# A change to a kernel

A Trainium2 kernel in raw Bass. Each change is traced through the code before it is run; then its result is given, and at the end why.

## The inputs

From the reference program:

~~~python
kernel_name = 'mk_decoder_preln_d1_seqx_r8_1c11e7'
~~~

The reference program's inputs, by name, type and shape:

~~~text
x: float32 [16, 256, 128]
ctx_1024: float32 [16, 1601, 128]
L0_attn_Wqkv: float32 [8, 24]
L0_attn_bqkv: float32 [24]
L0_attn_Wr: float32 [128, 128]
L0_attn_br: float32 [128]
L0_xattn_W: float32 [128, 128]
L0_xattn_b: float32 [128]
L0_ffn_gate_w: float32 [8, 128]
L0_ffn_gate_bias: float32 [8]
L0_ffn_w1: float32 [8, 256, 128]
L0_ffn_w2: float32 [8, 128, 256]
L0_ffn_w3: float32 [8, 256, 128]
L0_ffn_sw1: float32 [256, 128]
L0_ffn_sw2: float32 [128, 256]
L0_ffn_sw3: float32 [256, 128]
~~~

## The kernel

This version passes the check below. Parts that the changes do not touch are left out, as marked.

~~~python
from contextlib import ExitStack
import numpy as np
import concourse.bass as bass
from concourse import mybir
ALU = mybir.AluOpType
ACT = mybir.ActivationFunctionType
AX = mybir.AxisListType
F32 = mybir.dt.float32
F32R = mybir.dt.float32r
BF16 = mybir.dt.bfloat16
U32 = mybir.dt.uint32
P = 128
B, S, D = 16, 256, 128
T = S // P
NT = B * T
H = 16
HE = D // H
HA = 2
HG = H // HA
NG = 4
M = 1601
MB = M // P
MR = M - MB * P
MF = MB * P
NB = MB + 1
H0 = 7 * P
MF3 = H0 + 512
TAIL = M - MF3
HW = (H0, M - H0)
E = 8
INTER = 256
GT = 4
GN = GT * P
NGR = NT // GT
NE = E + 1
WS = NE * 2 * INTER // B
EPS = 1e-5
SCALE = float(1.0 / np.sqrt(np.float32(HE)))
NEG = -1.0e30
QROWS = 48
KROWS = 51
C_ID, C_MASK, C_U, C_ONE, C_CNT, C_BV, C_BR, C_BIAS, C_GB, C_IOTA, C_END = 0, 128, 256, 384, 512, 544, 672, 800, 804, 812, 820
def decoder_kernel(nc, x, ctx, ctxT, consts, wq, wk, wv, wr, wx, gate, w13, w2, out):
    with ExitStack() as stack:
        def sb(name, shape, dt=F32):
            return stack.enter_context(nc.sbuf_tensor(name, shape, dt))
        def sem(name):
            return stack.enter_context(nc.semaphore(name))
        ps = stack.enter_context(nc.psum_tensor("banks", [P, 8, 512], F32))
        dq = nc.dram_tensor("stack_parts", [2, HA, 3, P // HA, S], BF16).ap()
        cst = sb("cst", [P, C_END])
        ident_bf = sb("ident_bf", [P, P], BF16)
        mask_bf = sb("mask_bf", [P, NG, P], BF16)
        half = sb("half", [P, 2 * T])
        wq_sb, wk_sb, wv_sb = sb("wq_sb", [P, P]), sb("wk_sb", [P, P]), sb("wv_sb", [P, P])
        wr_sb, wx_sb = sb("wr_sb", [P, P]), sb("wx_sb", [P, P])
        gate_sb = sb("gate_sb", [P, E])
        w13_raw = sb("w13_raw", [P, WS])
        w13_hi = sb("w13_hi", [P, NE, 2 * INTER], F32R)
# ... lines 60 to 73 left out
        rstd2 = sb("rstd2", [P, 2, T])
        qk = sb("qk", [P, 2, S])
        qk_r = sb("qk_r", [P, 2, S])
        parts = sb("parts", [P, 3, 2, S], BF16)
        qst, kst = sb("qst", [P, HG, S], BF16), sb("kst", [P, HG, S], BF16)
# ... lines 79 to 82 left out
        emc = sb("emc", [P, T, H])
        mT = sb("mT", [H, S])
        mT_r = sb("mT_r", [H, S])
        mparts = sb("mparts", [H, 3, S], BF16)
        sv = sb("sv", [P, T, D])
        emsv = sb("emsv", [P, T, D])
# ... lines 89 to 100 left out
        info = sb("info", [P, NB, D])
        xprob = [sb(f"xprob{n}", [P, 7 * P]) for n in range(2)]
        xprobT = [sb(f"xprobT{n}", [P, 7, P]) for n in range(2)]
        xmax, xsum, xc, xcs, xw, xdiff = (sb(n, [P, 2 * T]) for n in ("xmax", "xsum", "xc", "xcs", "xw", "xdiff"))
        xmin, xden, xrec = (sb(n, [P, T]) for n in ("xmin", "xden", "xrec"))
        s = {n: sem(n) for n in (
            "consts_in", "weights_in", "x_first_in", "x_in", "const_done", "w13_in", "w13_raw_done", "w13_step",
            "ln1_stats", "ln1_aggr", "ln1_eps", "ln1_rstd", "xn1_done", "xb_done",
            "xn1T_ps", "xn1T_sb", "qk_ps", "v_ps", "qk_sb", "v_done",
            "split_step", "parts_done", "parts_out", "stack0_in", "stack1_in",
            "sv_ps", "sv_sb", "alpha_ps", "alpha_max", "max_clip", "negm_done", "mT_ps", "mT_sb",
            "msplit_step", "mrows0_in", "mrows1_in", "em_done", "emc_done", "emsv_done",
            "gamma_ps", "p_exp", "p_masked", "pv_ps", "oT_sb",
            "o_ps", "den_done", "rden_done", "num_done", "on_done", "onT_ps", "onT_sb", "wr_ps", "x2_done",
            "ln2_stats", "ln2_aggr", "ln2_eps", "ln2_rstd", "xn2_done", "xn2T_ps", "xn2T_sb", "q2_ps", "q2_sb", "q2_hi_done", "q2_lo_done",
            "infoT_in", "info_hi_done", "info_lo_done", "info_in",
            "xs_ps", "xmax_done", "xexp_done", "xt_ps", "xt_act", "xt_dve", "xpv_ps", "xrec_done", "x3_done",
            "half_done", "w2_in", "w13_hi_done", "w13_lo_done", "xt_sb", "xmin_done", "xdiff_done", "xc_done", "xw_step", "xden_done", "xw_done", "out_done")}
        def apart(eng, name, value):
            eng.wait_ge(s[name], value)
            eng.sem_inc(passed[eng.engine], 1)
        passed = {e.engine: sem(f"passed_{n}") for n, e in (("dve", nc.vector), ("pool", nc.gpsimd), ("sp", nc.sync))}
        def flat(b0, n):
            return ps[:].rearrange("p b n -> p (b n)")[:, b0 * 512:b0 * 512 + n]
        xn3 = xprob[0][:, 0:GN].rearrange("p (t d) -> p t d", t=GT)
        xn3T = xprob[1][:, 0:GN]
# ... lines 127 to 138 left out
        def shared_pass(step):
            def run(eng):
                step(-1, False, True, False)
                step(0, True, True, False)
                with eng.Fori(1, NGR - 1) as g:
                    step(g, True, True, True)
                step(NGR - 1, True, False, True)
            return run
        def routed_pass(eng, group):
            group(0, False)
            with eng.Fori(1, NGR) as g:
                group(g, True)
        def moe_pe(pe):
# ... lines 152 to 155 left out
            pe.wait_ge(s["oT_sb"], 2 * B)
            pe.wait_ge(s["p_exp"], 12 * B)
            def up(u, g, e, later):
                for z in range(2):
                    if later:
                        pe.wait_ge(s["h_done"], 2 * u - 1 + z)
                    for half_w in range(2):
                        w = slice(half_w * INTER + z * P, half_w * INTER + (z + 1) * P)
                        for n, (a, b) in enumerate(((w13_hi, x3_hi), (w13_lo, x3_hi), (w13_hi, x3_lo))):
                            mm = pe.matmul(ps[:, 2 * z + half_w, :], lhsT=a[:, e, w], rhs=b[:, bass.ds(g * GN, GN)],
                                           start=(n == 0), stop=(n == 2))
                    mm.then_inc(s["up_ps"], 1)
            def down(u, e, n):
                pe.wait_ge(s["h_done"], 2 * u + 2)
                for t in range(GT):
                    for z in range(2):
                        mm = pe.matmul(ps[:, 6 + n, t * D:(t + 1) * D], lhsT=h[n][z][:, t * P:(t + 1) * P], rhs=w2_sb[:, e, z, :],
                                       start=(z == 0), stop=(z == 1))
                mm.then_inc(s["y_ps"], 1)
            def step(g, new, nxt, later):
                f = g + 1
                if new:
# ... lines 178 to 199 left out
            def group(g, later):
                for e in range(E):
                    r = E * g + e
                    up(NGR + r, g, e, True)
                    if e == 0 and later or e >= 3:
                        pe.wait_ge(s["acc_done"], GT * (r - 2))
                    elif later:
                        pe.wait_ge(s["acc_done"], GT * (r - 2))
                    elif e == 1:
                        pe.wait_ge(s["shared_done"], NGR)
                    if e or later:
                        down(NGR + r - 1, (e - 1) % E, (e - 1) % 2)
# ... lines 212 to 214 left out
        def moe_act(act):
            def silu(u, later):
                for z in range(2):
                    act.wait_ge(s["up_ps"], 2 * u + z + 1)
                    if later:
                        act.wait_ge(s["h_done"], 2 * u - 1 + z)
                    act.activation(sil[z], ps[:, 2 * z, :], ACT.Silu).then_inc(s["silu_done"], 1)
            def step(g, new, nxt, later):
                f = g + 1
                if new:
                    silu(g, later)
                if nxt:
                    act.wait_ge(s["xn3T_ps"], f + 1)
                    if new:
                        act.wait_ge(s["lg_ps"], f)
                        act.wait_ge(s["x3_lo_done"], f)
                    act.copy(xn3T, ps[:, 4, :]).then_inc(s["xn3T_sb"], 1)
                    act.copy(x3_hi[:, bass.ds(f * GN, GN)], ps[:, 4, :]).then_inc(s["xn3T_sb"], 1)
            act.wait_ge(s["pv_ps"], NG * B)
            act.wait_ge(s["xt_ps"], 8 * B)
            shared_pass(step)(act)
            act.wait_ge(s["route"], 2)
            act.activation(ex[:], biased[:], ACT.Exp).then_inc(s["ex_done"], 1)
            def group(g, later):
                for e in range(E):
                    silu(NGR + E * g + e, True)
            routed_pass(act, group)
        def moe_dve(dve):
            dve.wait_ge(s["xt_ps"], 8 * B)
            apart(dve, "x3_done", 4 * B)
            def hidden(u, n, read):
                if read is not None:
                    dve.wait_ge(s["y_ps"], read)
                for z in range(2):
                    dve.wait_ge(s["silu_done"], 2 * u + z + 1)
                    dve.tensor_tensor(h[n][z], ps[:, 2 * z + 1, :], sil[z], ALU.mult).then_inc(s["h_done"], 1)
            def step(g, new, nxt, later):
                f = g + 1
                if new:
# ... lines 254 to 262 left out
                if nxt:
# ... lines 264 to 266 left out
                    for t in range(GT):
                        dve.tensor_scalar(xn3[:, t:t + 1, :], xall[:, bass.ds(GT * f + t, 1), :], mv3[:, t, 0:1], rstd3[:, 1, t:t + 1],
                                          ALU.subtract, ALU.mult).then_inc(s["xn3_done"], 1)
                if new:
                    dve.wait_ge(s["y_ps"], g + 1)
# ... lines 272 to 279 left out
            def route(ins):
                ins.then_inc(s["route"], 1)
                dve.wait_ge(s["route"], next(count))
            def wide(v):
                return v[:].unsqueeze(2).to_broadcast([P, NT, E])
            def by_expert(c0):
                return cst[:, c0:c0 + E].unsqueeze(1).to_broadcast([P, NT, E])
            dve.wait_ge(s["lg_sb"], NGR)
            route(dve.tensor_reduce(lmax[:], logit[:], AX.X, ALU.max))
            dve.tensor_tensor(biased[:], logit[:], wide(lmax), ALU.subtract).then_inc(s["route"], 1)
            next(count)
            dve.wait_ge(s["ex_done"], 1)
# ... lines 292 to 305 left out
            def add(g, e):
                r = E * g + e
                dve.wait_ge(s["y_ps"], NGR + r + 1)
                for t in range(GT):
                    xt = xall[:, bass.ds(GT * g + t, 1), :]
                    dve.scalar_tensor_tensor(xt, ps[:, 6 + e % 2, t * D:(t + 1) * D].unsqueeze(1), comb_g[:, t, e:e + 1], xt,
                                             ALU.mult, ALU.add).then_inc(s["acc_done"], 1)
# ... lines 313 to 335 left out
        def moe_pool(pool):
            def step(g, new, nxt, later):
                f = g + 1
                if nxt:
                    apart(pool, "ln3_aggr", GT * f + GT)
                    pool.tensor_scalar(rstd3[:, 0, :], mv3[:, :, 1], EPS, None, ALU.add).then_inc(s["ln3_eps"], 1)
                    pool.wait_ge(s["ln3_eps"], f + 1)
                    pool.tensor_tensor(rstd3[:, 1, :], rstd3[:, 0, :], half[:], ALU.pow).then_inc(s["ln3_rstd"], 1)
                    pool.wait_ge(s["xn3T_sb"], 2 * f + 2)
                    cols = bass.ds(f * GN, GN)
                    pool.tensor_tensor(x3_lo[:, cols], xn3T, x3_hi[:].bitcast(F32)[:, cols], ALU.subtract
                                       ).then_inc(s["x3_lo_done"], 1)
            shared_pass(step)(pool)
        block = stack.enter_context(nc.Block())
        def batches(step):
            def run(eng):
                step(-1, True, False, False, False)
                step(0, True, True, False, False)
                step(1, True, True, True, False)
                with eng.Fori(2, B - 1) as i:
                    step(i, True, True, True, True)
                step(B - 1, False, True, True, True)
                step(B, False, False, True, True)
                step(B + 1, False, False, False, True)
            return run
        KINDS = (2, 0, 1)
        KEY_BANKS = (5, 6, 3, 4)
        UNITS = [(t, hf) for t in range(T) for hf in range(2)]
        @block.sync
        def _(sp):
            xt = x.rearrange("b (t p) d -> p (b t) d", p=P)
            sp.dma_start(xall[:, 0:2 * T, :], xt[:, 0:2 * T, :]).then_inc(s["x_first_in"], 16)
            sp.dma_start(cst[:], consts).then_inc(s["consts_in"], 16)
            for dst, src in ((wq_sb, wq), (wk_sb, wk), (wv_sb, wv), (wr_sb, wr), (wx_sb, wx), (gate_sb, gate)):
                sp.dma_start(dst[:], src).then_inc(s["weights_in"], 16)
            sp.dma_start(infoT[:], ctxT[0]).then_inc(s["infoT_in"], 16)
            sp.dma_start(xall[:, 2 * T:NT, :], xt[:, 2 * T:NT, :]).then_inc(s["x_in"], 16)
            sp.dma_start(w2_sb[:], w2).then_inc(s["w2_in"], 16)
            def step(i, nxt, new, old, crs):
                j, k, f = i - 1, i - 2, i + 1
                if old and crs:
                    apart(sp, "info_hi_done", 3 * j)
                    apart(sp, "info_lo_done", 2 * j)
                    sp.dma_start(infoT[:], ctxT[bass.ds(j, 1)].rearrange("o d m -> (o d) m")).then_inc(s["infoT_in"], 16)
                if new:
                    if old:
                        apart(sp, "w13_lo_done", i)
                    sp.dma_start(w13_raw[:], w13[bass.ds(i, 1)].rearrange("o p n -> (o p) n")).then_inc(s["w13_in"], 16)
                    apart(sp, "msplit_step", 4 * i + 4)
                    for a in range(HA):
                        for c in range(3):
                            sp.dma_start(qst[64 * a + QROWS + c:64 * a + QROWS + c + 1], mparts[a * HG:(a + 1) * HG, c, :]
                                         ).then_inc(s[f"mrows{a}_in"], 16)
                if nxt:
                    apart(sp, "split_step", 4 * i + 8)
                    for z in range(2):
                        for a in range(HA):
                            sp.dma_start(dq[z, a].rearrange("c p t -> p c t"), parts[64 * a:64 * a + 64, :, z, :]
                                         ).then_inc(s["parts_out"], 16)
                    apart(sp, "parts_out", 64 * i + 128)
                if old:
                    if crs:
                        apart(sp, "xpv_ps", 4 * j)
                    sp.dma_start(info[:, 0:MB, :], ctx[bass.ds(j, 1), 0:MF, :].rearrange("o (m p) d -> p (o m) d", p=P)
                                 ).then_inc(s["info_in"], 16)
                    sp.dma_start(info[0:MR, MB, :], ctx[bass.ds(j, 1), MF:M, :].rearrange("o p d -> (o p) d")
                                 ).then_inc(s["info_in"], 16)
                if nxt:
                    rows = dq.rearrange("z a c (e g) t -> z a (c e) (g t)", e=HE)
                    for a in range(HA):
                        if new:
                            apart(sp, "gamma_ps", 12 * i + 6 * a + 6)
                        r = 64 * a
                        for n in (3, 2, 1):
                            sp.dma_start(qst[r:r + n * HE].rearrange("r g t -> r (g t)"), rows[0, a, 0:n * HE]
                                         ).then_inc(s[f"stack{a}_in"], 16)
                            for m in range(n):
                                sp.dma_start(kst[r + m * HE:r + (m + 1) * HE].rearrange("r g t -> r (g t)"),
                                             rows[1, a, (3 - n) * HE:(4 - n) * HE]).then_inc(s[f"stack{a}_in"], 16)
                            r += n * HE
            batches(step)(sp)
            out_tiles = out.rearrange("b (t p) d -> p (b t) d", p=P)
            with sp.Fori(0, NGR) as g:
                apart(sp, "acc_done", GT * E * g + GT * E)
                sp.dma_start(out_tiles[:, bass.ds(GT * g, GT), :], xall[:, bass.ds(GT * g, GT), :]).then_inc(s["out_done"], 16)
            sp.wait_ge(s["out_done"], 16 * NGR)
        @block.tensor
        def _(pe):
            pe.wait_ge(s["consts_in"], 16)
            pe.wait_ge(s["weights_in"], 16 * 6)
            pe.wait_ge(s["const_done"], 3)
            def step(i, nxt, new, old, crs):
                j, k, f = i - 1, i - 2, i + 1
                def alpha(u0, u1):
                    if not new:
                        return
                    for u in range(u0, u1):
                        n, kind = u // 3, u % 3
                        a, g0 = n // 2, 4 * (n % 2)
                        r = slice(64 * a, 64 * a + QROWS)
                        if u % 6 == 0:
                            pe.wait_ge(s[f"stack{a}_in"], 16 * 9 * i + 16 * 9)
                        if u == 0:
                            if old:
                                pe.wait_ge(s["p_exp"], 12 * i)
                        if u >= 2:
                            pe.wait_ge(s["alpha_max"], 12 * i + u - 1)
                        bank = ps[:, 5 + u % 2, :]
                        if kind == 0:
                            for c in range(4):
                                pe.matmul(bank[:, c * P:(c + 1) * P], lhsT=qst[r, g0 + c, 0:P], rhs=kst[r, g0 + c, 0:P],
                                          start=(c == 0), stop=False, skip_group_check=True)
                            mm = pe.matmul(bank, lhsT=ident_bf[:], rhs=mask_bf[:].rearrange("p a b -> p (a b)"),
                                           start=False, stop=True, skip_group_check=True)
                        else:
                            for c in range(2):
                                g = g0 + 2 * (kind - 1) + c
                                pe.matmul(bank[:, c * S:(c + 1) * S], lhsT=qst[r, g, P:S], rhs=kst[r, g, :],
                                          start=(c == 0), stop=False, skip_group_check=True)
                            mm = pe.matmul(bank.rearrange("p (c n) -> p c n", c=2)[:, :, P:S], lhsT=ident_bf[:],
                                           rhs=mask_bf[:, 0:2, :], start=False, stop=True, skip_group_check=True)
                        mm.then_inc(s["alpha_ps"], 1)
                def cross_scores(u):
                    if not crs:
                        return
                    t, hf = UNITS[u]
                    if u == 0:
# ... lines 463 to 477 left out
                def halves(u):
                    blocks = range(0, 7) if UNITS[u][1] == 0 else range(7, NB)
                    return blocks, (blocks[0:4], blocks[4:])
# ... lines 481 to 514 left out
                def gamma(n):
# ... lines 516 to 519 left out
                    for z, kind in enumerate(KINDS):
                        v = 3 * n + z
                        if v % 6 == 0:
                            pe.wait_ge(s[f"mrows{a}_in"], 48 * i + 48)
                        if v >= 4:
                            pe.wait_ge(s["p_exp"], 12 * i + v - 3)
                        if kind < 2:
                            for c in range(2):
# ... lines 528 to 530 left out
                        else:
                            for c in range(4):
                                mm = pe.matmul(ps[:, KEY_BANKS[v % 4], c * P:(c + 1) * P], lhsT=kst[r, g0 + c, P:S],
                                               rhs=qst[r, g0 + c, P:S], start=True, stop=True)
                        mm.then_inc(s["gamma_ps"], 1)
                def values(n):
                    if not new:
# ... lines 538 to 554 left out
                if old:
                    pe.wait_ge(s["oT_sb"], 2 * j + 2)
                    if not new:
                        pe.wait_ge(s["p_exp"], 12 * i)
                if new:
                    for t in range(T):
# ... lines 561 to 613 left out
                if new:
                    pe.wait_ge(s["negm_done"], i + 1)
                    if nxt:
                        pe.wait_ge(s["qk_sb"], 2 * f + 2)
                    for t in range(T):
                        mm = pe.transpose(ps[0:H, 7, t * P:(t + 1) * P], negm[:, t, :], ident)
# ... lines 620 to 646 left out
        def _(act):
            act.wait_ge(s["consts_in"], 16)
            def step(i, nxt, new, old, crs):
                j, k, f = i - 1, i - 2, i + 1
                def cross_exp(u):
                    if not crs:
                        return
                    t, hf = UNITS[u]
                    act.wait_ge(s["xmax_done"], 4 * k + u + 1)
                    if u >= 2:
                        act.wait_ge(s["xt_ps"], 8 * k + 2 * u - 2)
                    act.activation(xprob[hf][:, 0:HW[hf]], flat(0, HW[hf]), ACT.Exp, bias=xmax[:, u:u + 1],
                                   accum_out=xsum[:, u:u + 1]).then_inc(s["xexp_done"], 1)
                def cross_copy(u):
                    if not crs:
                        return
                    t, hf = UNITS[u]
                    blocks = 7 if hf == 0 else NB - 7
                    for z, (m0, m1) in enumerate(((0, 4), (4, blocks))):
                        act.wait_ge(s["xt_ps"], 8 * k + 2 * u + z + 1)
                        if u >= 2 and z == 0:
                            act.wait_ge(s["xpv_ps"], 4 * k + u - 1)
                        act.copy(xprobT[hf][:, m0:m1, :], ps[:, 3 + z, 0:(m1 - m0) * P].rearrange("p (m n) -> p m n", n=P)
                                 ).then_inc(s["xt_sb"], 1)
                def p_exp(n):
                    if not new:
                        return
                    for z, kind in enumerate(KINDS):
                        v = 3 * n + z
                        act.wait_ge(s["gamma_ps"], 12 * i + v + 1)
                        if z == 0 and n >= 2:
                            act.wait_ge(s["pv_ps"], NG * i + n - 1)
                        act.activation(prob[n % 2][:, kind * 512:(kind + 1) * 512], ps[:, KEY_BANKS[v % 4], :], ACT.Exp, scale=SCALE
                                       ).then_inc(s["p_exp"], 1)
                if new:
                    act.wait_ge(s["sv_ps"], i + 1)
                    act.copy(sv[:].rearrange("p t d -> p (t d)"), ps[:, 2, S:2 * S]).then_inc(s["sv_sb"], 1)
                cross_exp(0)
                cross_copy(0)
                if nxt:
                    act.wait_ge(s["xn1T_ps"], f + 1)
                    act.copy(xn1T[:], ps[:, 7, 0:S]).then_inc(s["xn1T_sb"], 1)
                cross_exp(1)
                if nxt:
                    act.wait_ge(s["qk_ps"], f + 1)
                    for z in range(2):
                        act.activation(qk[:, z, :], ps[:, 7, z * S:(z + 1) * S], ACT.Identity,
                                       bias=cst[:, C_BIAS + z:C_BIAS + z + 1]).then_inc(s["qk_sb"], 1)
                cross_copy(1)
                if old:
                    act.wait_ge(s["onT_ps"], j + 1)
                    act.copy(onT[:], ps[:, 3, 0:S]).then_inc(s["onT_sb"], 1)
                if new:
                    act.wait_ge(s["w13_in"], 16 * i + 16)
                    w = w13_hi[:].rearrange("p e n -> p (e n)")
                    act.copy(w[:, bass.ds(i * WS, WS)], w13_raw[:]).then_inc(s["w13_hi_done"], 1)
                cross_exp(2)
                if new:
                    act.wait_ge(s["negm_done"], i + 1)
                    act.wait_ge(s["mT_ps"], i + 1)
                    act.copy(mT[:], ps[0:H, 7, 0:S]).then_inc(s["mT_sb"], 1)
                cross_copy(2)
                if old:
                    act.wait_ge(s["infoT_in"], 16 * j + 16)
                    if crs:
                        act.wait_ge(s["xs_ps"], 4 * k + 3)
                    act.copy(info_hi[:, 0:H0], infoT[:, 0:H0]).then_inc(s["info_hi_done"], 1)
                cross_exp(3)
                if new:
# ... lines 716 to 718 left out
                cross_copy(3)
                p_exp(0)
                if crs:
                    act.wait_ge(s["xdiff_done"], k + 1)
                    act.activation(xc[:], xdiff[:], ACT.Exp).then_inc(s["xc_done"], 1)
                p_exp(1)
                if old:
                    act.wait_ge(s["xn2T_ps"], j + 1)
                    act.copy(xn2T[:], ps[:, 0, 0:S]).then_inc(s["xn2T_sb"], 1)
                if old:
                    if crs:
                        act.wait_ge(s["xs_ps"], 4 * k + 4)
                    act.copy(info_hi[:, H0:MF3], infoT[:, H0:MF3]).then_inc(s["info_hi_done"], 1)
                    act.copy(info_tail[:], infoT[:, MF3:M]).then_inc(s["info_hi_done"], 1)
                p_exp(2)
                if old:
                    act.wait_ge(s["q2_ps"], j + 1)
                    for dst in (q2_hi, q2):
                        act.activation(dst[:], ps[:, 1, 0:S], ACT.Identity, bias=cst[:, C_BIAS + 2:C_BIAS + 3]).then_inc(s["q2_sb"], 1)
                p_exp(3)
            batches(step)(act)
            moe_act(act)
        @block.vector
        def _(dve):
            dve.wait_ge(s["consts_in"], 16)
            dve.tensor_copy(ident_bf[:], ident).then_inc(s["const_done"], 1)
            dve.tensor_copy(mask_bf[:], cst[:, C_MASK:C_MASK + P].unsqueeze(1).to_broadcast([P, NG, P])).then_inc(s["const_done"], 1)
            dve.memset(vaug[:], 1.0)
            dve.memset(xprob[1][:], 0.0)
            dve.memset(kst[:], 1.0).then_inc(s["const_done"], 1)
            dve.wait_ge(s["const_done"], 3)
            def step(i, nxt, new, old, crs):
                j, k, f = i - 1, i - 2, i + 1
                def normalised(b, mvt, r, dst, rs, done):
                    dve.wait_ge(s[rs], b + 1)
                    for t in range(T):
                        dve.tensor_scalar(dst[:, t:t + 1, :], xall[:, bass.ds(2 * b + t, 1), :], mvt[:, t, 0:1], r[:, 1, t:t + 1],
                                          ALU.subtract, ALU.mult).then_inc(s[done], 1)
                def statistics(b, stt, mvt, stats, aggr):
                    for t in range(T):
                        dve.bn_stats(stt[:, t, :], xall[:, bass.ds(2 * b + t, 1), :]).then_inc(s[stats], 1)
                    apart(dve, stats, 2 * b + 2)
                    for t in range(T):
                        dve.bn_aggr(mvt[:, t, :], stt[:, t, :]).then_inc(s[aggr], 1)
                def alpha_max(u0, u1):
                    if not new:
                        return
                    for u in range(u0, u1):
                        n, kind = u // 3, u % 3
                        dve.wait_ge(s["alpha_ps"], 12 * i + u + 1)
                        bank = ps[:, 5 + u % 2, :]
                        if kind == 0:
                            dve.tensor_reduce(mx[:, 0, 4 * n:4 * n + 4], bank.rearrange("p (c n) -> p c n", c=4), AX.X,
                                              ALU.max).then_inc(s["alpha_max"], 1)
                        else:
                            h = 4 * n + 2 * (kind - 1)
                            dve.tensor_reduce(mx[:, 1, h:h + 2], bank.rearrange("p (c n) -> p c n", c=2), AX.X,
                                              ALU.max).then_inc(s["alpha_max"], 1)
                def cross_max(u):
                    if not crs:
                        return
                    t, hf = UNITS[u]
                    dve.wait_ge(s["xs_ps"], 4 * k + u + 1)
                    dve.tensor_reduce(xmax[:, u:u + 1], flat(0, HW[hf]), AX.X, ALU.max, negate=True).then_inc(s["xmax_done"], 1)
                def three_parts(name, count, src, rest, dst, ops):
                    work = ((lambda: dve.tensor_copy(dst[:, 0], src)),
                            (lambda: dve.tensor_tensor(rest, src, dst[:, 0], ALU.subtract)),
                            (lambda: dve.tensor_copy(dst[:, 1], rest)),
                            (lambda: dve.tensor_tensor(dst[:, 2], rest, dst[:, 1], ALU.subtract)))
                    for o in ops:
                        if o:
                            dve.wait_ge(s[name], 4 * count + o)
                        work[o]().then_inc(s[name], 1)
                def split_qk(ops):
                    if not nxt:
                        return
                    if 0 in ops:
                        dve.wait_ge(s["qk_sb"], 2 * f + 2)
                        if new:
                            dve.wait_ge(s["parts_out"], 64 * f)
                    three_parts("split_step", f, qk[:].rearrange("p z t -> p (z t)"), qk_r[:].rearrange("p z t -> p (z t)"),
                                parts[:].rearrange("p c z t -> p c (z t)"), ops)
                alpha_max(0, 1)
                if nxt:
                    if not new:
                        dve.wait_ge(s["x_first_in"], 16)
                    elif old and not crs:
                        dve.wait_ge(s["x_in"], 16)
                    statistics(f, st, mv, "ln1_stats", "ln1_aggr")
                cross_max(0)
                if new:
                    dve.wait_ge(s["v_ps"], i + 1)
                    dve.tensor_tensor(vaug[:, :, :, 0:HE], ps[:, 2, 0:S].rearrange("p (t h e) -> p t h e", t=T, e=HE),
                                      cst[:, C_BV:C_BV + D].rearrange("p (h e) -> p h e", e=HE).unsqueeze(1).to_broadcast([P, T, H, HE]),
                                      ALU.add).then_inc(s["v_done"], 1)
                alpha_max(1, 2)
                if old:
# ... lines 816 to 818 left out
                    o = ps[:, 3:3 + T, :].rearrange("p t (h e) -> p t h e", e=32)
                    dve.tensor_tensor(den[:], o[:, :, :, HE], emc[:], ALU.add).then_inc(s["den_done"], 1)
                    dve.tensor_tensor(num[:].rearrange("p t (h e) -> p t h e", e=HE), o[:, :, :, 0:HE],
                                      emsv[:].rearrange("p t (h e) -> p t h e", e=HE), ALU.add).then_inc(s["num_done"], 1)
                    dve.wait_ge(s["den_done"], j + 1)
                    dve.reciprocal(rden[:], den[:]).then_inc(s["rden_done"], 1)
                alpha_max(2, 3)
                if nxt:
                    normalised(f, mv, rstd, xn1, "ln1_rstd", "xn1_done")
                alpha_max(3, 6)
# ... lines 829 to 845 left out
                if old:
                    apart(dve, "x2_done", j + 1)
                    for t in range(T):
                        dve.bn_stats(st2[:, t, :], xall[:, bass.ds(2 * j + t, 1), :]).then_inc(s["ln2_stats"], 1)
                if new:
                    dve.wait_ge(s["mT_sb"], i + 1)
                    if old:
                        dve.wait_ge(s["mrows0_in"], 48 * i)
                        dve.wait_ge(s["mrows1_in"], 48 * i)
                    three_parts("msplit_step", i, mT[:], mT_r[:], mparts, range(4))
                if old:
                    apart(dve, "ln2_stats", 2 * j + 2)
                    for t in range(T):
                        dve.bn_aggr(mv2[:, t, :], st2[:, t, :]).then_inc(s["ln2_aggr"], 1)
                cross_max(3)
                if crs:
                    dve.wait_ge(s["xmax_done"], 4 * k + 4)
                    n2 = xmax[:].rearrange("p (t f) -> p t f", f=2)
                    dve.tensor_tensor(xmin[:], n2[:, :, 0], n2[:, :, 1], ALU.min).then_inc(s["xmin_done"], 1)
                if old:
                    normalised(j, mv2, rstd2, xn2, "ln2_rstd", "xn2_done")
                split_qk(range(4))
                if crs:
                    dve.wait_ge(s["xden_done"], k + 1)
                    dve.reciprocal(xrec[:], xden[:]).then_inc(s["xrec_done"], 1)
                def heads_out(n):
                    if new:
                        dve.wait_ge(s["pv_ps"], NG * i + 2 * n + 2)
                        dve.tensor_copy(oT[:, 2 * n:2 * n + 2, :], ps[:, 7, :].rearrange("p (n t) -> p n t", n=2)
                                        ).then_inc(s["oT_sb"], 1)
                heads_out(0)
                if crs:
                    dve.wait_ge(s["xw_done"], k + 1)
                    dve.wait_ge(s["xpv_ps"], 4 * k + 4)
                    for hf in range(2):
                        if hf:
                            dve.wait_ge(s["x3_done"], 4 * k + 2)
                        for t in range(T):
                            u = 2 * t + hf
                            dve.scalar_tensor_tensor(xall[:, bass.ds(2 * k + t, 1), :], ps[:, 2, u * P:(u + 1) * P].unsqueeze(1),
                                                     xw[:, u:u + 1], xall[:, bass.ds(2 * k + t, 1), :], ALU.mult, ALU.add
                                                     ).then_inc(s["x3_done"], 1)
                if old:
                    dve.wait_ge(s["q2_sb"], 2 * j + 2)
                    dve.tensor_tensor(q2_lo[:], q2[:], q2_hi[:].bitcast(F32), ALU.subtract).then_inc(s["q2_lo_done"], 1)
                heads_out(1)
            batches(step)(dve)
            moe_dve(dve)
        @block.gpsimd
        def _(pool):
# ... lines 896 to 898 left out
            def inverse_deviation(b, mvt, r, aggr, eps, rs):
                apart(pool, aggr, 2 * b + 2)
                pool.tensor_scalar(r[:, 0, :], mvt[:, :, 1], EPS, None, ALU.add).then_inc(s[eps], 1)
                pool.wait_ge(s[eps], b + 1)
                pool.tensor_tensor(r[:, 1, :], r[:, 0, :], half[:, 0:T], ALU.pow).then_inc(s[rs], 1)
            def step(i, nxt, new, old, crs):
                j, k, f = i - 1, i - 2, i + 1
                def info_low(part, cols):
                    if old:
                        pool.wait_ge(s["info_hi_done"], 3 * j + part + 1)
                        pool.tensor_tensor(info_lo[:, cols], infoT[:, cols], info_hi[:, cols].bitcast(F32), ALU.subtract
                                           ).then_inc(s["info_lo_done"], 1)
                def masked(n):
                    if not new:
                        return
                    for z, kind in enumerate(KINDS):
                        apart(pool, "p_exp", 12 * i + 3 * n + z + 1)
                        v = prob[n % 2][:, kind * 512:(kind + 1) * 512]
                        v = v.rearrange("p (c q) -> p c q", c=2)[:, :, 0:P] if kind < 2 else v.rearrange("p (c q) -> p c q", c=4)
                        pool.affine_select(out=v, in_=v, compare_op=ALU.is_gt, fill=0.0, base=0,
                                           pattern=[[0, 4 if kind == 2 else 2], [1, P]], channel_multiplier=-1
                                           ).then_inc(s["p_masked"], 1)
                if nxt:
                    inverse_deviation(f, mv, rstd, "ln1_aggr", "ln1_eps", "ln1_rstd")
                if old:
                    pool.wait_ge(s["rden_done"], j + 1)
                    pool.wait_ge(s["num_done"], j + 1)
                    pool.tensor_tensor(on[:].rearrange("p t (h e) -> p (t h) e", e=HE), num[:].rearrange("p t (h e) -> p (t h) e", e=HE),
                                       rden[:].rearrange("p t h -> p (t h)").unsqueeze(2).to_broadcast([P, T * H, HE]), ALU.mult
                                       ).then_inc(s["on_done"], 1)
                if new:
                    pool.wait_ge(s["w13_hi_done"], i + 1)
                    cols = bass.ds(i * WS, WS)
                    pool.tensor_tensor(w13_lo[:].rearrange("p e n -> p (e n)")[:, cols], w13_raw[:],
                                       w13_hi[:].rearrange("p e n -> p (e n)").bitcast(F32)[:, cols], ALU.subtract
                                       ).then_inc(s["w13_lo_done"], 1)
                if old:
                    inverse_deviation(j, mv2, rstd2, "ln2_aggr", "ln2_eps", "ln2_rstd")
                if new:
                    pool.wait_ge(s["em_done"], i + 1)
                    pool.tensor_tensor(emc[:].rearrange("p t h -> p (t h)"), em[:].rearrange("p t h -> p (t h)"), cst[:, C_CNT:C_CNT + T * H],
                                       ALU.mult).then_inc(s["emc_done"], 1)
                    pool.wait_ge(s["sv_sb"], i + 1)
                    pool.tensor_tensor(emsv[:].rearrange("p t (h e) -> p (t h) e", e=HE), sv[:].rearrange("p t (h e) -> p (t h) e", e=HE),
                                       em[:].rearrange("p t h -> p (t h)").unsqueeze(2).to_broadcast([P, T * H, HE]), ALU.mult
                                       ).then_inc(s["emsv_done"], 1)
                if crs:
                    pool.wait_ge(s["xmin_done"], k + 1)
                    n2 = xmax[:].rearrange("p (t f) -> p t f", f=2)
                    pool.tensor_tensor(xdiff[:].rearrange("p (t f) -> p t f", f=2), xmin[:].unsqueeze(2).to_broadcast([P, T, 2]), n2,
                                       ALU.subtract).then_inc(s["xdiff_done"], 1)
                info_low(0, slice(0, H0))
                masked(0)
# ... lines 952 to 959 left out
                if crs:
                    pool.wait_ge(s["xrec_done"], k + 1)
                    pool.tensor_tensor(xw[:].rearrange("p (t f) -> p t f", f=2), xc[:].rearrange("p (t f) -> p t f", f=2),
                                       xrec[:].unsqueeze(2).to_broadcast([P, T, 2]), ALU.mult).then_inc(s["xw_done"], 1)
                masked(3)
                info_low(1, slice(H0, MF3))
                if new:
                    pool.tensor_tensor(xb[:], xall[:, bass.ds(2 * i, T), :],
                                       cst[:, C_BR:C_BR + D].unsqueeze(1).to_broadcast([P, T, D]), ALU.add).then_inc(s["xb_done"], 1)
            batches(step)(pool)
            moe_pool(pool)
# ... lines 971 to 985 left out
def kernel(**inputs):
# ... lines 987 to 993 left out
        rows = slice(h * HE, (h + 1) * HE)
# ... lines 995 to 998 left out
    order = lambda b: np.tile(np.repeat(b, HG), HA)
    consts = constants(np.tile(bqkv[2 * HE:], H), a["L0_attn_br"], order(bqkv[0:HE]), order(bqkv[HE:2 * HE]), a["L0_xattn_b"],
# ... lines 1001 to 1012 left out
    args = [nc.dram_tensor(n, v.shape, mybir.dt.from_np(v.dtype), kind="ExternalInput").ap() for n, v in arrays.items()]
    out = nc.dram_tensor("out", (B, S, D), F32, kind="ExternalOutput").ap()
# ... lines 1015 to 1018 left out
~~~

## The check

Each version is built for the chip and then run in the instruction-level simulator with its race detector on. The run must end, and the outputs must be finite and agree with the reference within bounds. A version can fail by a data race, a semaphore race, a deadlock, NaN or inf, wrong values, a read of memory that it has not written, or a refusal by the build. The simulator fills memory that was never written with NaN and refuses most reads of bytes that still belong to an earlier tile. The race detector takes semaphore waits and drains, with what follows from them, as order. Queue order serves between TensorE's matmuls and transposes, except in the row-tile case below; on another engine it does not order a compute instruction's write after an earlier compute instruction's read, whatever the distance. It also counts as data races, when nothing orders them, two engines on one PSUM bank and 32-partition quadrant, reads included; two matmuls from different row tiles of one tiling mode into one bank and quadrant; and two Pool instructions in which different Q7 cores both read or both write the same 16 partitions, the cores being counted from each operand's start partition. A wait on an engine's compute instruction covers its earlier compute instructions. Most reads of SBUF or PSUM bytes last written under another tensor's name are refused, padding included.

## Change 1, to the kernel above

~~~diff
--- before.py
+++ after.py
@@ -47,7 +47,8 @@
         def sem(name):
             return stack.enter_context(nc.semaphore(name))
         ps = stack.enter_context(nc.psum_tensor("banks", [P, 8, 512], F32))
-        dq = nc.dram_tensor("stack_parts", [2, HA, 3, P // HA, S], BF16).ap()
+        dq = nc.dram_tensor("q_parts", [HA, 3, P // HA, S], BF16).ap()
+        dk = nc.dram_tensor("k_stack", [HA, 6, P // HA, S], BF16).ap()
         cst = sb("cst", [P, C_END])
         ident_bf = sb("ident_bf", [P, P], BF16)
         mask_bf = sb("mask_bf", [P, NG, P], BF16)
@@ -107,7 +108,7 @@
             "consts_in", "weights_in", "x_first_in", "x_in", "const_done", "w13_in", "w13_raw_done", "w13_step",
             "ln1_stats", "ln1_aggr", "ln1_eps", "ln1_rstd", "xn1_done", "xb_done",
             "xn1T_ps", "xn1T_sb", "qk_ps", "v_ps", "qk_sb", "v_done",
-            "split_step", "parts_done", "parts_out", "stack0_in", "stack1_in",
+            "split_cast", "split_sub", "parts_done", "parts_out", "stack0_in", "stack1_in",
             "sv_ps", "sv_sb", "alpha_ps", "alpha_max", "max_clip", "negm_done", "mT_ps", "mT_sb",
             "msplit_step", "mrows0_in", "mrows1_in", "em_done", "emc_done", "emsv_done",
             "gamma_ps", "p_exp", "p_masked", "pv_ps", "oT_sb",
@@ -381,18 +382,32 @@
                     if old:
                         apart(sp, "w13_lo_done", i)
                     sp.dma_start(w13_raw[:], w13[bass.ds(i, 1)].rearrange("o p n -> (o p) n")).then_inc(s["w13_in"], 16)
+                if nxt:
+                    apart(sp, "split_sub", 2 * i + 4)
+                    for a in range(HA):
+                        sp.dma_start(dq[a].rearrange("c p t -> p c t"), parts[64 * a:64 * a + 64, :, 0, :]).then_inc(s["parts_out"], 16)
+                        for c, (s0, s1) in enumerate(((0, 3), (3, 5), (5, 6))):
+                            sp.dma_start(dk[a, s0:s1].rearrange("c p t -> p c t"),
+                                         parts[64 * a:64 * a + 64, c, 1, :].unsqueeze(1).to_broadcast([64, s1 - s0, S])
+                                         ).then_inc(s["parts_out"], 16)
+                if new:
                     apart(sp, "msplit_step", 4 * i + 4)
                     for a in range(HA):
                         for c in range(3):
                             sp.dma_start(qst[64 * a + QROWS + c:64 * a + QROWS + c + 1], mparts[a * HG:(a + 1) * HG, c, :]
                                          ).then_inc(s[f"mrows{a}_in"], 16)
                 if nxt:
-                    apart(sp, "split_step", 4 * i + 8)
-                    for z in range(2):
-                        for a in range(HA):
-                            sp.dma_start(dq[z, a].rearrange("c p t -> p c t"), parts[64 * a:64 * a + 64, :, z, :]
-                                         ).then_inc(s["parts_out"], 16)
-                    apart(sp, "parts_out", 64 * i + 128)
+                    apart(sp, "parts_out", 16 * 8 * i + 16 * 16)
+                    for a in range(HA):
+                        if new:
+                            apart(sp, "gamma_ps", 12 * i + 6 * a + 6)
+                        r = 64 * a
+                        sp.dma_start(kst[r:r + QROWS].rearrange("r g t -> r (g t)"),
+                                     dk[a].rearrange("c (e g) t -> (c e) (g t)", e=HE)).then_inc(s[f"stack{a}_in"], 16)
+                        for n in (3, 2, 1):
+                            sp.dma_start(qst[r:r + n * HE].rearrange("r g t -> r (g t)"),
+                                         dq[a, 0:n].rearrange("c (e g) t -> (c e) (g t)", e=HE)).then_inc(s[f"stack{a}_in"], 16)
+                            r += n * HE
                 if old:
                     if crs:
                         apart(sp, "xpv_ps", 4 * j)
@@ -400,19 +415,6 @@
                                  ).then_inc(s["info_in"], 16)
                     sp.dma_start(info[0:MR, MB, :], ctx[bass.ds(j, 1), MF:M, :].rearrange("o p d -> (o p) d")
                                  ).then_inc(s["info_in"], 16)
-                if nxt:
-                    rows = dq.rearrange("z a c (e g) t -> z a (c e) (g t)", e=HE)
-                    for a in range(HA):
-                        if new:
-                            apart(sp, "gamma_ps", 12 * i + 6 * a + 6)
-                        r = 64 * a
-                        for n in (3, 2, 1):
-                            sp.dma_start(qst[r:r + n * HE].rearrange("r g t -> r (g t)"), rows[0, a, 0:n * HE]
-                                         ).then_inc(s[f"stack{a}_in"], 16)
-                            for m in range(n):
-                                sp.dma_start(kst[r + m * HE:r + (m + 1) * HE].rearrange("r g t -> r (g t)"),
-                                             rows[1, a, (3 - n) * HE:(4 - n) * HE]).then_inc(s[f"stack{a}_in"], 16)
-                            r += n * HE
             batches(step)(sp)
             out_tiles = out.rearrange("b (t p) d -> p (b t) d", p=P)
             with sp.Fori(0, NGR) as g:
@@ -434,7 +436,7 @@
                         a, g0 = n // 2, 4 * (n % 2)
                         r = slice(64 * a, 64 * a + QROWS)
                         if u % 6 == 0:
-                            pe.wait_ge(s[f"stack{a}_in"], 16 * 9 * i + 16 * 9)
+                            pe.wait_ge(s[f"stack{a}_in"], 16 * 4 * i + 16 * 4)
                         if u == 0:
                             if old:
                                 pe.wait_ge(s["p_exp"], 12 * i)
@@ -668,6 +670,16 @@
                             act.wait_ge(s["xpv_ps"], 4 * k + u - 1)
                         act.copy(xprobT[hf][:, m0:m1, :], ps[:, 3 + z, 0:(m1 - m0) * P].rearrange("p (m n) -> p m n", n=P)
                                  ).then_inc(s["xt_sb"], 1)
+                def split_cast(c):
+                    if not nxt:
+                        return
+                    if c == 0:
+                        if new:
+                            act.wait_ge(s["parts_out"], 16 * 8 * f)
+                        act.wait_ge(s["qk_sb"], 2 * f + 2)
+                    else:
+                        act.wait_ge(s["split_sub"], 2 * f + 1)
+                    act.copy(parts[:, c], (qk, qk_r)[c][:]).then_inc(s["split_cast"], 1)
                 def p_exp(n):
                     if not new:
                         return
@@ -692,6 +704,7 @@
                     for z in range(2):
                         act.activation(qk[:, z, :], ps[:, 7, z * S:(z + 1) * S], ACT.Identity,
                                        bias=cst[:, C_BIAS + z:C_BIAS + z + 1]).then_inc(s["qk_sb"], 1)
+                split_cast(0)
                 cross_copy(1)
                 if old:
                     act.wait_ge(s["onT_ps"], j + 1)
@@ -700,6 +713,7 @@
                     act.wait_ge(s["w13_in"], 16 * i + 16)
                     w = w13_hi[:].rearrange("p e n -> p (e n)")
                     act.copy(w[:, bass.ds(i * WS, WS)], w13_raw[:]).then_inc(s["w13_hi_done"], 1)
+                split_cast(1)
                 cross_exp(2)
                 if new:
                     act.wait_ge(s["negm_done"], i + 1)
@@ -731,11 +745,11 @@
                     act.copy(info_hi[:, H0:MF3], infoT[:, H0:MF3]).then_inc(s["info_hi_done"], 1)
                     act.copy(info_tail[:], infoT[:, MF3:M]).then_inc(s["info_hi_done"], 1)
                 p_exp(2)
+                p_exp(3)
                 if old:
                     act.wait_ge(s["q2_ps"], j + 1)
                     for dst in (q2_hi, q2):
                         act.activation(dst[:], ps[:, 1, 0:S], ACT.Identity, bias=cst[:, C_BIAS + 2:C_BIAS + 3]).then_inc(s["q2_sb"], 1)
-                p_exp(3)
             batches(step)(act)
             moe_act(act)
         @block.vector
@@ -780,24 +794,15 @@
                     t, hf = UNITS[u]
                     dve.wait_ge(s["xs_ps"], 4 * k + u + 1)
                     dve.tensor_reduce(xmax[:, u:u + 1], flat(0, HW[hf]), AX.X, ALU.max, negate=True).then_inc(s["xmax_done"], 1)
-                def three_parts(name, count, src, rest, dst, ops):
+                def three_parts(name, count, src, rest, dst):
                     work = ((lambda: dve.tensor_copy(dst[:, 0], src)),
                             (lambda: dve.tensor_tensor(rest, src, dst[:, 0], ALU.subtract)),
                             (lambda: dve.tensor_copy(dst[:, 1], rest)),
                             (lambda: dve.tensor_tensor(dst[:, 2], rest, dst[:, 1], ALU.subtract)))
-                    for o in ops:
+                    for o in range(4):
                         if o:
                             dve.wait_ge(s[name], 4 * count + o)
                         work[o]().then_inc(s[name], 1)
-                def split_qk(ops):
-                    if not nxt:
-                        return
-                    if 0 in ops:
-                        dve.wait_ge(s["qk_sb"], 2 * f + 2)
-                        if new:
-                            dve.wait_ge(s["parts_out"], 64 * f)
-                    three_parts("split_step", f, qk[:].rearrange("p z t -> p (z t)"), qk_r[:].rearrange("p z t -> p (z t)"),
-                                parts[:].rearrange("p c z t -> p c (z t)"), ops)
                 alpha_max(0, 1)
                 if nxt:
                     if not new:
@@ -852,7 +857,7 @@
                     if old:
                         dve.wait_ge(s["mrows0_in"], 48 * i)
                         dve.wait_ge(s["mrows1_in"], 48 * i)
-                    three_parts("msplit_step", i, mT[:], mT_r[:], mparts, range(4))
+                    three_parts("msplit_step", i, mT[:], mT_r[:], mparts)
                 if old:
                     apart(dve, "ln2_stats", 2 * j + 2)
                     for t in range(T):
@@ -864,7 +869,6 @@
                     dve.tensor_tensor(xmin[:], n2[:, :, 0], n2[:, :, 1], ALU.min).then_inc(s["xmin_done"], 1)
                 if old:
                     normalised(j, mv2, rstd2, xn2, "ln2_rstd", "xn2_done")
-                split_qk(range(4))
                 if crs:
                     dve.wait_ge(s["xden_done"], k + 1)
                     dve.reciprocal(xrec[:], xden[:]).then_inc(s["xrec_done"], 1)
@@ -926,6 +930,11 @@
                     pool.tensor_tensor(on[:].rearrange("p t (h e) -> p (t h) e", e=HE), num[:].rearrange("p t (h e) -> p (t h) e", e=HE),
                                        rden[:].rearrange("p t h -> p (t h)").unsqueeze(2).to_broadcast([P, T * H, HE]), ALU.mult
                                        ).then_inc(s["on_done"], 1)
+                if nxt:
+                    pool.wait_ge(s["split_cast"], 2 * f + 1)
+                    pool.tensor_tensor(qk_r[:], qk[:], parts[:, 0], ALU.subtract).then_inc(s["split_sub"], 1)
+                    pool.wait_ge(s["split_cast"], 2 * f + 2)
+                    pool.tensor_tensor(parts[:, 2], qk_r[:], parts[:, 1], ALU.subtract).then_inc(s["split_sub"], 1)
                 if new:
                     pool.wait_ge(s["w13_hi_done"], i + 1)
                     cols = bass.ds(i * WS, WS)
~~~

### Trace

1. Hunks in order.
- DRAM `dq` becomes [2,3,64,256] and `dk` [2,6,64,256] is new.
- `split_step` is replaced by `split_cast` and `split_sub`.
- SP: the writes of `dq`/`dk` move ahead of the `msplit_step` wait. The stack loads come next, and the `info` loads last.
- PE: the `stack{a}_in` wait goes from 144 to 64 per batch.
- ACT: `split_cast(0)` and `split_cast(1)` are added, and `p_exp(3)` moves ahead of the q2 activations.
- DVE: `split_qk` is removed, and `three_parts` loses `ops`.
- Pool: two subtracts are added before the `w13_lo` subtract.

2. Is the layout of the stacks kept? The old loop gave kst rows 0–23 part 0 three times, rows 24–39 part 1 twice and rows 40–47 part 2 once. The new slots (0,3), (3,5), (5,6) hold parts 0, 1, 2. `dk[a]` as `"c (e g) t -> (c e) (g t)"` with e=8, g=8 gives 48 rows of 2048, which is kst[r:r+48]. For qst, n=3,2,1 takes parts 0..n-1, as before. The source broadcast has step 0; the Trainium skill's DMA rules let a source repeat, and each destination element is named once. Values agree.

3. Counts. `parts_out` rises by 2·(1+3)·16 = 128 per step. At i=-1 SP waits -128+256 = 128; at i=0 it waits 256; at i=14, 2048. ACT at i=0 (f=1) waits 128, the total after step -1. `stack{a}_in` rises by 4·16 = 64 per step; PE at i=0 waits 64, and at i=15, 1024. `split_sub` rises by 2 per step; SP waits 2i+4, which is 2 at i=-1 and 4 at i=0. All are reachable and exact.

4. Can one increment stand in for another? The second `split_cast` follows `act.wait_ge(s["split_sub"], 2 * f + 1)`, so it comes after Pool has passed 2f+1. The next batch's first cast follows `parts_out`, hence SP's `split_sub` wait, hence Pool's second subtract. The second `split_sub` follows ACT's wait through `split_cast` 2f+2. The next `stack{a}_in` increments follow `gamma_ps`, which PE reaches after its alpha wait. No wait is ambiguous.

5. Reuse of `qk`, `qk_r` and `parts`.
- ACT rewrites `qk` one step later. Its own read in `split_cast(0)` and Pool's read are both covered by its earlier wait on `split_sub` 2f+1.
- Pool rewrites `qk_r`. ACT's read is covered by the 2f+2 wait. Pool's own read goes through `split_sub`, SP, `parts_out`, ACT's cast, then Pool's wait on 2f+1.
- `parts[:, 0]` and `parts[:, 1]` are written after ACT's `parts_out` wait, and `parts[:, 2]` after Pool's wait on those casts.
- Pool's second subtract reads `qk_r` written by its first. The 2f+2 wait follows that subtract's completion through ACT, and both operands start at partition 0 on all 128.

6. Legality. `act.copy(parts[:, c], …)` takes [128,2,256] fp32 to bf16 in SBUF. The Pool subtracts mix fp32 with bf16, all in SBUF; no PSUM is involved. Exact rounding on ACT matters little, because each later part holds the remainder of the earlier.

7. Can the new ACT–Pool exchange lock? ACT's onT copy needs Pool's `on_done`, which Pool issues before the new subtracts. ACT's w13 copy precedes `split_cast(1)`; `w13_in` is issued by SP before its `split_sub` wait. Pool's `w13_hi_done` wait is met by an ACT copy that does not depend on Pool's second subtract. mT follows `split_cast(1)`, and `msplit_step` follows mT; SP waits for it only after `split_sub`. No cycle appears.

8. Can the late `info` load lock? SP now waits `gamma_ps` 12i+12 and then `xpv_ps` 4j. Info j serves k=j in step i+1, while gamma of step i waits on `mrows` and `p_exp`. SP supplies both before it blocks. At i=15 nxt is false and the stack part falls away. This closes by batch indices.

9. The moved `p_exp(3)`. It needs `gamma_ps` 12i+12 and `pv_ps` 4i+2. Gamma v=11 needs `p_exp` 12i+8, from n=2. DVE's q2 wait stands after `heads_out(0)`, and nothing printed on the path to `p_exp(3)` needs q2. One coverage shrinks: `p_exp` 12i no longer covers the q2 activation's read of bank 1. The next use of banks 0–1 is the cross scores on that q2, which need q2 and q2_lo; their wait lines are left out.

10. Waits lost with `split_qk`. DVE no longer waits on `qk_sb`, which covered PE's reads of xn1. The next step's `alpha_ps` 12(i+1)+1 wait covers PE's earlier transposes before DVE rewrites `st`, `mv` or `xn1`. PE still waits `qk_sb` before mT enters bank 7.

11. DRAM reuse. Step i-1's stack loads read `dq`/`dk`, and step i rewrites them. Is the read finished? Issue order on SP does not order completion. The only waits on `stack1_in` are PE's, at alpha u=6. The old write stood behind `msplit_step`, hence behind all twelve alphas. The new one stands behind `split_sub` 2i+4, hence PE's qk matmuls of step i.

12. For a=0 the alpha at u=0 opens the step. xn1 comes after `alpha_max(2, 3)`, so qk follows alpha 0: closed. For a=1 PE issuing u=6 before qk would give the order. PE's placement lies in left-out lines. If alpha(6..) fills the gap before qk, order holds. No printed line settles PE's placement.

13. Weighing. Counts, layout, the ACT–Pool handshake and queue cycles all close. The riskiest access is the rewrite of `dq[1]`/`dk[1]` without the msplit wait. It is ordered if qk follows alpha u=6 on PE, which the interleaving makes plausible. The forecast is a pass, with a data race there as the chief alternative.

Verdict before the run: it passes the check (chance of passing: 64 in 100).

### Result

The version passed the check.

## Why change 1 passed

A near version deadlocked:

~~~text
DeadlockException: Deadlock detected!
simulate(): machine quiescent with 52 timeline(s) still parked — deadlock:
  core 0 I-2171: parked on SemWait { wait: SyncWait { sync_type: semaphore, id: 105, ant_name: Some("w13_in"), wait_mode: sem_ge_imm, wait_value: Some(16), wait_reg: None }, receive_overhead_ns: 8 }
  core 0 I-2896: parked on SemWait { wait: SyncWait { sync_type: semaphore, id: 133, ant_name: Some("mT_sb"), wait_mode: sem_ge_imm, wait_value: Some(1), wait_reg: None }, receive_overhead_ns: 7 }
[cut]
~~~

From that version to this one:

~~~diff
--- before.py
+++ after.py
@@ -379,4 +379,8 @@
                     apart(sp, "info_lo_done", 2 * j)
                     sp.dma_start(infoT[:], ctxT[bass.ds(j, 1)].rearrange("o d m -> (o d) m")).then_inc(s["infoT_in"], 16)
+                if new:
+                    if old:
+                        apart(sp, "w13_lo_done", i)
+                    sp.dma_start(w13_raw[:], w13[bass.ds(i, 1)].rearrange("o p n -> (o p) n")).then_inc(s["w13_in"], 16)
                 if nxt:
                     apart(sp, "split_sub", 2 * i + 4)
@@ -388,7 +392,4 @@
                                          ).then_inc(s["parts_out"], 16)
                 if new:
-                    if old:
-                        apart(sp, "w13_lo_done", i)
-                    sp.dma_start(w13_raw[:], w13[bass.ds(i, 1)].rearrange("o p n -> (o p) n")).then_inc(s["w13_in"], 16)
                     apart(sp, "msplit_step", 4 * i + 4)
                     for a in range(HA):
~~~

The easiest place to break is the new ACT–Pool–SP ring around the w13 load. On ACT, `split_cast(1)` stands after `act.wait_ge(s["w13_in"], 16 * i + 16)`. Pool's second subtract waits `split_cast` 2f+2, and SP waits `apart(sp, "split_sub", 2 * i + 4)`. The passing version issues the `w13_raw` DMA before that SP wait, so ACT's `w13_in` wait of a step does not depend on that step's `split_sub` wait.

In the near version the DMA stood after it. At i=0 (f=1) SP wants `split_sub` 4. Pool's fourth increment wants `split_cast` 4, and ACT reaches that cast only after `w13_in` 16, which SP has not yet issued. That is a closed ring. The message shows it: I-2171 is parked on `w13_in` >= 16. I-2896, parked on `mT_sb` >= 1, is likely DVE's wait before `three_parts`, since ACT's mT copy stands behind `split_cast(1)`.

The rule comes from the code and the message: each engine takes its waits in program order, so a load must be issued before a wait that depends on its arrival. The kernel before change 1 also issued the load first; its split ran on DVE, with no printed `w13_in` wait of its own but behind `dve.wait_ge(s["mT_sb"], i + 1)`, and so behind ACT's.

On a chip. No chip run of this version is shown, and a pass in the simulator leaves that open.

The trace in hindsight. The forecast was right. Step 7 decided it: "`w13_in` is issued by SP before its `split_sub` wait" is the line that the near version lacked, though step 13 named another access as the riskiest. Step 8 is false in "SP supplies both before it blocks": SP supplies only the mrows increments, while `p_exp` is incremented by ACT's Exp activations. The conclusion there survives. Step 12 misplaces a line: ACT's xn1T copy, which PE's qk matmuls need, stands before `cross_exp(1)`, after `cross_copy(0)`; only ACT's qk activations stand after `cross_exp(1)`. Steps 9 and 12 rested on left-out PE lines. The pass settles step 12's doubt for the race detector: some order keeps the rewrite of `dq[1]` and `dk[1]` behind the earlier loads, probably alpha u=6 before the qk matmuls. The recounted semaphore values (128, 256, 2048; 64, 1024; 2, 4) hold.

To carry over. When work moves to another engine and SP gains a wait on its result, list every DMA that SP issues after that wait, and check that no engine in the chain waits for one of them first.
